# Grouped 3x7 convolution correlation and dilated 1x1-convolution mean, combined by maximum

A Trainium2 kernel in raw Bass, and a series of changes to it. Each change is traced through the code, then its result is given.

Each call of `image(n, ...)` runs the convolution phase of image n (except in the last call) together with the finishing phase of image n-1 (except in the first), eight images in all, with a `Fori` over pairs in the middle. The tensor engine convolves into `ps_conv`, transposes `y_sb` and `t1`, contracts them into `ps_a`, which is the first 256 columns of bank 0 of `ps_p7`, and then forms each output half in `ps_p7` and `ps_t13`. The scalar engine makes the float32r high parts other than `aT_hi` and the relu, the vector engine makes the low parts, box sums and final maximum, and gpsimd forms `t1` and `t2` from `xn`. The sync engine loads two parities of `xn` and stores two slots of `out_sb`. All ordering between engines is by hand-written counting semaphores, with eight halves or four chunks counted per image.

## The reference

~~~python
import numpy as np
import jax
import jax.numpy as jnp
def _softmax(x, axis=-1):
    return jax.nn.softmax(x, axis=axis)
def _gelu(x):
    return jax.nn.gelu(x, approximate=True)
def _silu(x):
    return jax.nn.silu(x)
def _sigmoid(x):
    return jax.nn.sigmoid(x)
def _layernorm(x, axis=-1, eps=1e-5):
    m = jnp.mean(x, axis=axis, keepdims=True)
    v = jnp.var(x, axis=axis, keepdims=True)
    return (x - m) / jnp.sqrt(v + eps)
def _scatter_add(tgt, idx, src, axis=0):
    return tgt.at[idx].add(src)
def _segment_sum(src, seg, n):
    return jax.ops.segment_sum(src, seg, n)
kernel_name = 'mk_conv_seq_d1_conv_nchw128_aab832'
def setup_inputs(seed: int = 0):
    np.random.seed(seed)
    _w = jnp.asarray
    def _rec_inputs():
        import jax
        import jax.numpy as jnp
        _gk = jax.random.key(seed)
        x = -0.0002928 + 1 * jax.random.normal(jax.random.fold_in(_gk, 1), (8, 128, 64, 64), jnp.float32)
        return x
    x = _rec_inputs()
    def _L0_conv_setup():
        import math
        import jax, jax.numpy as jnp
        import numpy as np
        def _unfold(x, kh, kw, dh, dw, ph, pw):
            n, c, h, w = x.shape
            xp = jnp.pad(x, ((0, 0), (0, 0), (ph, ph), (pw, pw)))
            patches = jnp.stack([xp[:, :, i * dh:i * dh + h, j * dw:j * dw + w] for i in range(kh) for j in range(kw)], axis=2)
            return patches
        key = jax.random.key(seed)
        k1, k2, k3, k4 = jax.random.split(key, 4)
        n, c, h, w = (8, 128, 64, 64)
        x = jax.random.normal(k1, (n, c, h, w), dtype=jnp.float32)
        p1_w = 0.1 * jax.random.normal(k2, (1, c, h, 1), dtype=jnp.float32)
        p7_w = jax.random.normal(k3, (c, c), dtype=jnp.float32) / np.sqrt(c)
        p10_w = jax.random.normal(k4, (c * 21, c // 4), dtype=jnp.float32) / np.sqrt(c // 4)
        return {'x': x, 'p1_w': p1_w, 'p7_w': p7_w, 'p10_w': p10_w}
    _L0_conv_all = _L0_conv_setup()
    _L0_conv_in = {k: v for k, v in _L0_conv_all.items() if k in ('p1_w', 'p7_w', 'p10_w', )}
    del _L0_conv_all
    return {
        "x": x,
        "L0_conv_p1_w": _L0_conv_in["p1_w"],
        "L0_conv_p7_w": _L0_conv_in["p7_w"],
        "L0_conv_p10_w": _L0_conv_in["p10_w"],
    }
def reference(x, L0_conv_p1_w, L0_conv_p7_w, L0_conv_p10_w):
    import jax
    import jax.numpy as jnp
    def _L0_conv_ref(x, p1_w, p7_w, p10_w):
        import math
        import jax, jax.numpy as jnp
        import numpy as np
        def _unfold(x, kh, kw, dh, dw, ph, pw):
            n, c, h, w = x.shape
            xp = jnp.pad(x, ((0, 0), (0, 0), (ph, ph), (pw, pw)))
            patches = jnp.stack([xp[:, :, i * dh:i * dh + h, j * dw:j * dw + w] for i in range(kh) for j in range(kw)], axis=2)
            return patches
        n, c, h, w = x.shape
        g = 4
        t1 = p1_w * x
        t2 = x + t1
        t4 = jax.nn.relu(x)
        t5 = _unfold(x, 3, 7, 1, 1, 1, 3)
        t7 = jnp.einsum('oc,nchw->nohw', p7_w, t4)
        t8 = _unfold(t7, 1, 5, 1, 3, 0, 6)
        t9 = x[:, :, None] - t8
        xg = t2.reshape(n, g, c // g, h, w)
        wg = p10_w.reshape(g, c * 21 // g, c // g)
        t10 = jnp.einsum('ngihw,goi->ngohw', xg, wg).reshape(n, c * 21, h, w)
        t1f = t1.reshape(n, c, h * w)
        t5f = t5.reshape(n, c * 21, h * w)
        t11 = jnp.einsum('nck,nmk->ncm', t1f, t5f) / math.sqrt(h * w)
        t12 = t9.mean(2)
        t13 = jnp.einsum('ncm,nmk->nck', t11, t10.reshape(n, c * 21, h * w))
        t13 = t13.reshape(n, c, h, w) / math.sqrt(c * 21)
        return jnp.maximum(t13, t12)
    def _gn(v, G=32, eps=1e-5):
        B_, C_, H_, W_ = v.shape
        g = v.reshape(B_, G, C_ // G, H_, W_)
        m = jnp.mean(g, axis=(2, 3, 4), keepdims=True)
        s = jnp.var(g, axis=(2, 3, 4), keepdims=True)
        return ((g - m) / jnp.sqrt(s + eps)).reshape(v.shape)
    def _ln_c(v, eps=1e-6):
        m = jnp.mean(v, axis=1, keepdims=True)
        s = jnp.var(v, axis=1, keepdims=True)
        return (v - m) / jnp.sqrt(s + eps)
    def _ln_t(v, eps=1e-5):
        m = jnp.mean(v, axis=-1, keepdims=True)
        s = jnp.var(v, axis=-1, keepdims=True)
        return (v - m) / jnp.sqrt(s + eps)
    def _to_tokens(v):
        B_, C_, H_, W_ = v.shape
        return v.reshape(B_, C_, H_ * W_).transpose(0, 2, 1)
    def _from_tokens(t, like):
        B_, C_, H_, W_ = like.shape
        return t.transpose(0, 2, 1).reshape(B_, C_, H_, W_)
    x = _L0_conv_ref(x, L0_conv_p1_w, L0_conv_p7_w, L0_conv_p10_w)
    return x
_drawn_inputs = setup_inputs
def setup_inputs(seed=0):
    import zlib
    import numpy as np
    out = dict(_drawn_inputs(seed))
    spreads = {}
    factors = {}
    for name, (base, spread) in spreads.items():
        noise = np.random.default_rng([zlib.crc32(name.encode()), seed]).standard_normal(out[name].shape)
        drawn = base * np.exp(spread * noise) if base else spread * noise
        out[name] = jnp.asarray(drawn.astype(out[name].dtype))
    for name, factor in factors.items():
        out[name] = (out[name] * factor).astype(out[name].dtype)
    return out
~~~

## The kernel

This version passes the check below.

~~~python
from contextlib import ExitStack
import concourse.bass as bass
from concourse import mybir
P = 128
N_IMG, C, H, W = 8, 128, 64, 64
GROUPS = 4
CG = C // GROUPS
KH, KW = 3, 7
TAPS = KH * KW
PIX = H * W
HALF = 512
ROWS, COLS = 16, 32
UNITS = 8
FS = 4
BH, BW = 33, 35
XG = BH * BW
JH, JW = 2, 4
LO, RB_W = 3, 38
PS_W = 35
SCALE = 1.0 / ((H * W) ** 0.5 * (C * TAPS) ** 0.5)
FIFTH = -1.0 / 5.0
F32 = mybir.dt.float32
F32R = mybir.dt.float32r
ALU = mybir.AluOpType
ACT = mybir.ActivationFunctionType
EXTRAS = {
    0: [], 1: [],
    2: [("T", 0), ("F", 0), ("T", 1)],
    3: [("T", 2), ("F", 1), ("T", 3)],
    4: [("F", 2), ("T", 4), ("F", 3)],
    5: [("T", 5), ("F", 4), ("T", 6)],
    6: [("F", 5), ("T", 7), ("F", 6)],
    7: [("F", 7)],
}
def conv_seq_kernel(nc, x_nat, x_conv, p1, p7T, p10, ident_in, out):
    with ExitStack() as ctx:
        def sb(name, shape, dt=F32):
            return ctx.enter_context(nc.sbuf_tensor(name, shape, dt))
        def psum(name, shape):
            return ctx.enter_context(nc.psum_tensor(name, shape, F32))
        def sem(name):
            return ctx.enter_context(nc.semaphore(name))
        conv_w_hi = sb("conv_w_hi", [P, GROUPS, JH, JW, P], F32R)
        conv_w_lo = sb("conv_w_lo", [P, GROUPS, JH, JW, P], F32R)
        p7_raw = sb("p7_raw", [P, P])
        p7_hi = sb("p7_hi", [P, P], F32R)
        p7_lo = sb("p7_lo", [P, P], F32R)
        ident = sb("ident", [P, P])
        p1_sb = sb("p1_sb", [P, H])
        p1_plus = sb("p1_plus", [P, H])
        xg_raw = sb("xg_raw", [P, 2, XG])
        xg_hi = sb("xg_hi", [P, 2, XG], F32R)
        xg_lo = sb("xg_lo", [P, 2, XG], F32R)
        xn = sb("xn", [P, 2, FS, 2 * HALF])
        t1 = sb("t1", [P, 2, HALF])
        t1T = sb("t1T", [P, 2, 4, 4, 2, P], F32R)
        y_sb = sb("y_sb", [P, 2, HALF])
        yT_hi = sb("yT_hi", [P, 2, 4, 4, GROUPS * CG], F32R)
        yT_lo = sb("yT_lo", [P, 2, 4, 4, GROUPS * CG], F32R)
        a_cross = sb("a_cross", [P, P])
        aT = sb("aT", [P, P])
        aT_hi = sb("aT_hi", [P, P], F32R)
        aT_lo = sb("aT_lo", [P, P], F32R)
        relu_pad = sb("relu_pad", [P, 2, ROWS, RB_W])
        pair_sum = sb("pair_sum", [P, 2, ROWS, PS_W])
        box = sb("box", [P, 2, ROWS, COLS])
        box_hi = sb("box_hi", [P, 2, HALF], F32R)
        box_lo = sb("box_lo", [P, 2, HALF], F32R)
        t2 = sb("t2", [P, 2, HALF])
        t2_hi = sb("t2_hi", [P, 2, HALF], F32R)
        t2_lo = sb("t2_lo", [P, 2, HALF], F32R)
        out_sb = sb("out_sb", [P, 2, HALF])
        w_raw = xn[:, 1, :, :].rearrange("p f k -> p (f k)")[:, 0:GROUPS * TAPS * CG]
        w_hi = yT_hi[:].rearrange("p q t r m -> p (q t r m)")[:, 0:GROUPS * TAPS * CG]
        w_lo = yT_lo[:].rearrange("p q t r m -> p (q t r m)")[:, 0:GROUPS * TAPS * CG]
        ps_conv = psum("ps_conv", [P, 2, HALF])
        ps_y = psum("ps_y", [P, HALF])
        ps_t = psum("ps_t", [P, HALF])
        ps_p7 = psum("ps_p7", [P, 2, HALF])
        ps_t13 = psum("ps_t13", [P, 2, HALF])
        ps_a = ps_p7[:, 0, 0:2 * P]
        w_loaded = sem("w_loaded")
        small_loaded = sem("small_loaded")
        xg_loaded = [sem(f"xg_loaded{i}") for i in range(2)]
        xn_loaded = [[sem(f"xn_loaded{p}{f}") for f in range(FS)] for p in range(2)]
        w_zeroed = sem("w_zeroed")
        w_hi_ready = sem("w_hi_ready")
        w_lo_ready = sem("w_lo_ready")
        w_placed = sem("w_placed")
        p1_plus_ready = sem("p1_plus_ready")
        p7h_ready = sem("p7h_ready")
        p7l_ready = sem("p7l_ready")
        relu_zeroed = sem("relu_zeroed")
        xh_ready = sem("xh_ready")
        xl_ready = sem("xl_ready")
        conv_done = sem("conv_done")
        y_copied = sem("y_copied")
        ytr_done = sem("ytr_done")
        yth_ready = sem("yth_ready")
        ytl_ready = sem("ytl_ready")
        t1_ready = sem("t1_ready")
        ttr_done = sem("ttr_done")
        tth_ready = sem("tth_ready")
        ttl_ready = sem("ttl_ready")
        a_done = sem("a_done")
        a_cross_ready = sem("a_cross_ready")
        aT_steps = sem("aT_steps")
        relu_ready = sem("relu_ready")
        box_steps = sem("box_steps")
        boxh_ready = sem("boxh_ready")
        boxl_ready = sem("boxl_ready")
        t2_ready = sem("t2_ready")
        t2h_ready = sem("t2h_ready")
        t2l_ready = sem("t2l_ready")
        p7_done = sem("p7_done")
        t13_done = sem("t13_done")
        base_ready = sem("base_ready")
        out_ready = sem("out_ready")
        stored = [sem(f"stored{i}") for i in range(2)]
        AT_STEPS = 3
        BOX_STEPS = 4
        W_PLACE_ENGINES = 3
        def wait(eng, s, value):
            if not (isinstance(value, int) and value <= 0):
                eng.wait_ge(s, value)
        def images(eng, run):
            run(0, 0, 0, True, False)
            with eng.Fori(0, (N_IMG - 2) // 2) as i:
                run(2 * i + 1, i, 1, True, True)
                run(2 * i + 2, i + 1, 0, True, True)
            run(N_IMG - 1, (N_IMG - 1) // 2, 1, True, True)
            run(N_IMG, N_IMG // 2, 0, False, True)
        block = ctx.enter_context(nc.Block())
        @block.sync
        def _(sp):
            def load_group(n, kk, g):
                wait(sp, xh_ready, 4 * n + g - 1)
                wait(sp, xl_ready, 4 * n + g - 1)
                sp.dma_start(xg_raw[:, g % 2, :], x_conv[n, g, :, :]).then_inc(xg_loaded[g % 2], 16)
            def load_chunk(n, par, f, before):
                if before is not None:
                    sp.wait_ge(out_ready, 8 * before + 2 * f + 2)
                sp.dma_start(xn[:, par, f, :], x_nat[n, :, f, :]).then_inc(xn_loaded[par][f], 16)
            def store(n, h):
                wait(sp, out_ready, 8 * n + h + 1)
                sp.dma_start(out[n, :, h // 2, (h % 2) * HALF:(h % 2 + 1) * HALF],
                             out_sb[:, h % 2, :]).then_inc(stored[h % 2], 16)
            w_src = p10.rearrange("(g c t) i -> c g (t i)", g=GROUPS, t=TAPS)
            for b in range(4):
                sp.dma_start(w_raw[CG * b:CG * (b + 1), :].rearrange("p (g m) -> p g m", g=GROUPS),
                             w_src).then_inc(w_loaded, 16)
            load_group(0, 0, 0)
            sp.dma_start(p1_sb[:], p1).then_inc(small_loaded, 16)
            sp.dma_start(ident[:], ident_in).then_inc(small_loaded, 16)
            sp.dma_start(p7_raw[:], p7T).then_inc(small_loaded, 16)
            load_group(0, 0, 1)
            for f in range(FS):
                load_chunk(0, 0, f, None)
            def image(n, k, par, conv, fin):
                more = not isinstance(n, int) or n < N_IMG - 1
                if isinstance(n, int) and n == 0:
                    wait(sp, w_hi_ready, 1)
                    wait(sp, w_lo_ready, 1)
                if conv:
                    load_group(n, 0, 2)
                    load_group(n, 0, 3)
                if more:
                    load_group(n + 1, 0, 0)
                if fin:
                    store(n - 1, 0)
                if more:
                    load_group(n + 1, 0, 1)
                if fin:
                    store(n - 1, 1)
                for f in range(FS):
                    if more:
                        load_chunk(n + 1, 1 - par, f, n - 1 if fin else None)
                    if fin and f < FS - 1:
                        store(n - 1, 2 * f + 2)
                        store(n - 1, 2 * f + 3)
            images(sp, image)
            for s in stored:
                sp.wait_ge(s, 16 * 4 * N_IMG)
        @block.gpsimd
        def _(pool):
            nc.gpsimd.memset(conv_w_hi[:].bitcast(F32), 0.0).then_inc(w_zeroed, 1)
            nc.gpsimd.memset(conv_w_lo[:].bitcast(F32), 0.0).then_inc(w_zeroed, 1)
            nc.gpsimd.memset(relu_pad[:], 0.0).then_inc(relu_zeroed, 1)
            def by_rows(src, f):
                return src[:, ROWS * f:ROWS * (f + 1)].unsqueeze(2).broadcast_to([P, ROWS, COLS])
            def half_of(par, h):
                return xn[:, par, h // 2, (h % 2) * HALF:(h % 2 + 1) * HALF].rearrange("p (a b) -> p a b", a=ROWS)
            def t1_half(n, k, par, h):
                wait(pool, ttr_done, 8 * n + h - 1)
                pool.wait_ge(xn_loaded[par][h // 2], 16 * k + 16)
                nc.gpsimd.tensor_tensor(t1[:, h % 2, :].rearrange("p (a b) -> p a b", a=ROWS),
                                        half_of(par, h), by_rows(p1_sb, h // 2), ALU.mult).then_inc(t1_ready, 1)
            def t2_half(m, par, h):
                wait(pool, t2h_ready, 8 * m + max(h - 1, 0))
                wait(pool, t2l_ready, 8 * m + max(h - 1, 0))
                nc.gpsimd.tensor_tensor(t2[:, h % 2, :].rearrange("p (a b) -> p a b", a=ROWS),
                                        half_of(par, h), by_rows(p1_plus, h // 2), ALU.mult).then_inc(t2_ready, 1)
            pool.wait_ge(small_loaded, 48)
            pool.wait_ge(p1_plus_ready, 1)
            def image(n, k, par, conv, fin):
                for kind, h in (("t2", 0), ("t2", 1), ("t1", 0), ("t1", 1), ("t1", 2), ("t2", 2), ("t1", 3),
                                ("t2", 3), ("t1", 4), ("t2", 4), ("t2", 5), ("t1", 5), ("t1", 6), ("t2", 6),
                                ("t1", 7), ("t2", 7)):
                    if kind == "t1" and conv:
                        t1_half(n, k, par, h)
                    if kind == "t2" and fin:
                        t2_half(n - 1, 1 - par, h)
            images(pool, image)
        @block.scalar
        def _(act):
            def copy(dst, src):
                return nc.scalar.activation(dst, src, ACT.Copy)
            def split_group(n, s, kk):
                act.wait_ge(xg_loaded[s], 16 * kk + 16)
                copy(xg_hi[:, s, :], xg_raw[:, s, :]).then_inc(xh_ready, 1)
            def relu(m, k, par, f):
                wait(act, box_steps, BOX_STEPS * (4 * m + f))
                act.wait_ge(xn_loaded[par][f], 16 * k + 16)
                nc.scalar.activation(relu_pad[:, :, :, LO:LO + COLS],
                                     xn[:, par, f, :].rearrange("p (w a b) -> p w a b", w=2, a=ROWS),
                                     ACT.Relu).then_inc(relu_ready, 1)
            def prepare(m, h):
                wait(act, t13_done, 8 * m + max(h - 1, 0))
                act.wait_ge(box_steps, BOX_STEPS * (4 * m + h // 2 + 1))
                copy(box_hi[:, h % 2, :], box[:, h % 2, :, :].rearrange("p a b -> p (a b)")).then_inc(boxh_ready, 1)
                act.wait_ge(t2_ready, 8 * m + h + 1)
                copy(t2_hi[:, h % 2, :], t2[:, h % 2, :]).then_inc(t2h_ready, 1)
            def y_high(idx, u):
                wait(act, ytr_done, idx + 1)
                copy(yT_hi[:, u % 2, :, :, CG * (u // 2):CG * (u // 2 + 1)],
                     ps_y[:].rearrange("p (t r i) -> p t r i", t=4, r=4)).then_inc(yth_ready, 1)
            act.wait_ge(w_loaded, 64)
            copy(w_hi, w_raw).then_inc(w_hi_ready, 1)
            act.wait_ge(small_loaded, 48)
            copy(p7_hi[:], p7_raw[:]).then_inc(p7h_ready, 1)
            split_group(0, 0, 0)
            act.wait_ge(w_zeroed, 2)
            act.wait_ge(w_hi_ready, 1)
            place_blocks(nc, copy, conv_w_hi, w_hi, 0, w_placed)
            split_group(0, 1, 0)
            act.wait_ge(relu_zeroed, 1)
            def image(n, k, par, conv, fin):
                for u in range(UNITS):
                    if conv:
                        act.wait_ge(conv_done, 8 * n + u + 1)
                        wait(act, ytr_done, 8 * n + u - 1)
                        copy(y_sb[:, u % 2, :], ps_conv[:, u % 2, :]).then_inc(y_copied, 1)
                    if u == 0:
                        if fin:
                            y_high(8 * n - 1, UNITS - 1)
                            m, mk, mpar = n - 1, k - 1 + par, 1 - par
                            relu(m, mk, mpar, 0)
                            prepare(m, 0)
                            prepare(m, 1)
                            relu(m, mk, mpar, 1)
                    if u == 1 and fin:
                        act.wait_ge(a_done, n)
                        nc.scalar.activation(a_cross[:], ps_a[:, P:2 * P], ACT.Copy,
                                             scale=SCALE).then_inc(a_cross_ready, 1)
                    if u > 0 and conv:
                        y_high(8 * n + u - 1, u - 1)
                    for kind, h in EXTRAS[u]:
                        if kind == "T" and conv:
                            act.wait_ge(ttr_done, 8 * n + h + 1)
                            q, r = h // 2 % 2, h // 4 * 2 + h % 2
                            copy(t1T[:, q, :, r, 0, :],
                                 ps_t[:].rearrange("p (t c) -> p t c", t=4)).then_inc(tth_ready, 1)
                        if kind == "F" and fin and h + 2 < 8:
                            prepare(m, h + 2)
                    if u in (2, 4) and fin:
                        relu(m, mk, mpar, u // 2 + 1)
                    if u % 2 and conv:
                        g = u // 2 + 2
                        if g < GROUPS or not isinstance(n, int) or n < N_IMG - 1:
                            split_group(n, g % 2, 2 * n + g // 2)
            images(act, image)
        @block.vector
        def _(dve):
            def low(dst, exact, high):
                return nc.vector.tensor_tensor(dst, exact, high.bitcast(F32), ALU.subtract)
            def split_group(idx, s):
                dve.wait_ge(xh_ready, idx + 1)
                low(xg_lo[:, s, :], xg_raw[:, s, :], xg_hi[:, s, :]).then_inc(xl_ready, 1)
            def box_sums(m, f):
                base = BOX_STEPS * (4 * m + f)
                dve.wait_ge(relu_ready, 4 * m + f + 1)
                nc.vector.tensor_tensor(pair_sum[:, 0], relu_pad[:, 0, :, 0:PS_W],
                                        relu_pad[:, 1, :, 1:1 + PS_W], ALU.add).then_inc(box_steps, 1)
                nc.vector.tensor_tensor(pair_sum[:, 1], relu_pad[:, 1, :, 0:PS_W],
                                        relu_pad[:, 0, :, 2:2 + PS_W], ALU.add).then_inc(box_steps, 1)
                wait(dve, boxh_ready, 8 * m + 2 * f)
                wait(dve, boxl_ready, 8 * m + 2 * f)
                dve.wait_ge(box_steps, base + 2)
                nc.vector.tensor_tensor(box[:], pair_sum[:, :, :, 0:COLS],
                                        pair_sum[:, :, :, LO:LO + COLS], ALU.add).then_inc(box_steps, 1)
                dve.wait_ge(box_steps, base + 3)
                nc.vector.tensor_tensor(box[:], box[:], relu_pad[:, :, :, 2 * LO:2 * LO + COLS],
                                        ALU.add).then_inc(box_steps, 1)
            def prepare(m, h):
                dve.wait_ge(boxh_ready, 8 * m + h + 1)
                low(box_lo[:, h % 2, :], box[:, h % 2, :, :].rearrange("p a b -> p (a b)"),
                    box_hi[:, h % 2, :]).then_inc(boxl_ready, 1)
                dve.wait_ge(t2h_ready, 8 * m + h + 1)
                low(t2_lo[:, h % 2, :], t2[:, h % 2, :], t2_hi[:, h % 2, :]).then_inc(t2l_ready, 1)
            def y_low(idx, u):
                dve.wait_ge(yth_ready, idx + 1)
                high = yT_hi[:, u % 2, :, :, CG * (u // 2):CG * (u // 2 + 1)]
                low(yT_lo[:, u % 2, :, :, CG * (u // 2):CG * (u // 2 + 1)],
                    ps_y[:].rearrange("p (t r i) -> p t r i", t=4, r=4), high).then_inc(ytl_ready, 1)
            def output_half(m, h, par):
                dve.wait_ge(p7_done, 8 * m + h + 1)
                wait(dve, stored[h % 2], 16 * (4 * m + h // 2))
                nc.vector.scalar_tensor_tensor(
                    out=out_sb[:, h % 2, :], in0=ps_p7[:, h % 2, :], scalar=FIFTH,
                    in1=xn[:, par, h // 2, (h % 2) * HALF:(h % 2 + 1) * HALF],
                    op0=ALU.mult, op1=ALU.add).then_inc(base_ready, 1)
                dve.wait_ge(t13_done, 8 * m + h + 1)
                dve.wait_ge(base_ready, 8 * m + h + 1)
                nc.vector.tensor_tensor(out_sb[:, h % 2, :], ps_t13[:, h % 2, :], out_sb[:, h % 2, :],
                                        ALU.max).then_inc(out_ready, 1)
            dve.wait_ge(small_loaded, 48)
            nc.vector.tensor_scalar_add(p1_plus[:], p1_sb[:], 1.0).then_inc(p1_plus_ready, 1)
            dve.wait_ge(w_hi_ready, 1)
            low(w_lo, w_raw, w_hi).then_inc(w_lo_ready, 1)
            dve.wait_ge(p7h_ready, 1)
            low(p7_lo[:], p7_raw[:], p7_hi[:]).then_inc(p7l_ready, 1)
            split_group(0, 0)
            dve.wait_ge(w_zeroed, 2)
            dve.wait_ge(w_lo_ready, 1)
            place_blocks(nc, nc.vector.tensor_copy, conv_w_lo, w_lo, 0, w_placed)
            split_group(1, 1)
            def image(n, k, par, conv, fin):
                m, mpar = n - 1, 1 - par
                for u in range(UNITS):
                    if u == 0 and fin:
                        y_low(8 * n - 1, UNITS - 1)
                        box_sums(m, 0)
                        prepare(m, 0)
                        prepare(m, 1)
                    if u == 1 and fin:
                        dve.wait_ge(a_cross_ready, n)
                        nc.vector.scalar_tensor_tensor(
                            out=aT[:], in0=ps_a[:, 0:P], scalar=SCALE, in1=a_cross[:],
                            op0=ALU.mult, op1=ALU.add).then_inc(aT_steps, 1)
                        dve.wait_ge(aT_steps, AT_STEPS * m + 1)
                        nc.vector.tensor_copy(aT_hi[:], aT[:]).then_inc(aT_steps, 1)
                        dve.wait_ge(aT_steps, AT_STEPS * m + 2)
                        low(aT_lo[:], aT[:], aT_hi[:]).then_inc(aT_steps, 1)
                    if u > 0 and conv:
                        y_low(8 * n + u - 1, u - 1)
                    if u == 1 and fin:
                        box_sums(m, 1)
                    for kind, h in EXTRAS[u]:
                        if kind == "T" and conv:
                            dve.wait_ge(tth_ready, 8 * n + h + 1)
                            q, r = h // 2 % 2, h // 4 * 2 + h % 2
                            low(t1T[:, q, :, r, 1, :], ps_t[:].rearrange("p (t c) -> p t c", t=4),
                                t1T[:, q, :, r, 0, :]).then_inc(ttl_ready, 1)
                        if kind == "F" and fin:
                            output_half(m, h, mpar)
                            if h + 2 < 8:
                                prepare(m, h + 2)
                    if u in (3, 4) and fin:
                        box_sums(m, u - 1)
                    if u % 2 and conv:
                        g = u // 2 + 2
                        if g < GROUPS or not isinstance(n, int) or n < N_IMG - 1:
                            dve.wait_ge(conv_done, 8 * n + u + 1)
                            split_group(4 * n + g, g % 2)
            images(dve, image)
        @block.tensor
        def _(pe):
            def products(dst, w_parts, x_parts, start, stop):
                (wh, wl), (xh, xl) = w_parts, x_parts
                nc.tensor.matmul(dst, wh, xh, start=start, stop=False)
                nc.tensor.matmul(dst, wh, xl, start=False, stop=False)
                return nc.tensor.matmul(dst, wl, xh, start=False, stop=stop)
            def conv_unit(n, u):
                g, q = u // 2, u % 2
                pe.wait_ge(xh_ready, 4 * n + g + 1)
                pe.wait_ge(xl_ready, 4 * n + g + 1)
                wait(pe, y_copied, 8 * n + u - 1)
                xs = [part[:, g % 2, :].rearrange("p (a b) -> p a b", a=BH) for part in (xg_hi, xg_lo)]
                for jh in range(JH):
                    for jw in range(JW):
                        view = [x[:, q * ROWS + jh:q * ROWS + jh + ROWS, jw:jw + COLS] for x in xs]
                        last = products(ps_conv[:, q, :].rearrange("p (a b) -> p a b", a=ROWS),
                                        (conv_w_hi[:, g, jh, jw, :], conv_w_lo[:, g, jh, jw, :]), view,
                                        start=(jh == 0 and jw == 0), stop=(jh == JH - 1 and jw == JW - 1))
                last.then_inc(conv_done, 1)
            def transpose_y(idx, u):
                pe.wait_ge(y_copied, idx + 1)
                wait(pe, ytl_ready, idx)
                wait(pe, yth_ready, idx)
                for t in range(4):
                    last = nc.tensor.transpose(ps_y[:, P * t:P * (t + 1)],
                                               y_sb[:, u % 2, P * t:P * (t + 1)], ident[:])
                last.then_inc(ytr_done, 1)
            def transpose_t1(idx, h):
                pe.wait_ge(t1_ready, idx + 1)
                wait(pe, ttl_ready, idx)
                wait(pe, tth_ready, idx)
                for t in range(4):
                    last = nc.tensor.transpose(ps_t[:, P * t:P * (t + 1)],
                                               t1[:, h % 2, P * t:P * (t + 1)], ident[:])
                last.then_inc(ttr_done, 1)
            def y_times_t1(m):
                wait(pe, out_ready, 8 * m)
                pe.wait_ge(yth_ready, 8 * m + 8)
                pe.wait_ge(ytl_ready, 8 * m + 8)
                pe.wait_ge(tth_ready, 8 * m + 8)
                pe.wait_ge(ttl_ready, 8 * m + 8)
                tiles = [(q, t, r) for q in range(2) for t in range(4) for r in range(4)]
                for i, (q, t, r) in enumerate(tiles):
                    nc.tensor.matmul(ps_a[:, :], yT_hi[:, q, t, r, :],
                                     t1T[:, q, t, r, :, :].rearrange("p s c -> p (s c)"),
                                     start=(i == 0), stop=False)
                    last = nc.tensor.matmul(ps_a[:, P:2 * P], yT_lo[:, q, t, r, :], t1T[:, q, t, r, 0, :],
                                            start=False, stop=(i == len(tiles) - 1))
                last.then_inc(a_done, 1)
            def output_half(m, h):
                s = h % 2
                pe.wait_ge(boxh_ready, 8 * m + h + 1)
                pe.wait_ge(boxl_ready, 8 * m + h + 1)
                if h >= 2:
                    pe.wait_ge(out_ready, 8 * m + h - 1)
                pe.wait_ge(aT_steps, AT_STEPS * m + AT_STEPS)
                products(ps_p7[:, s, :], (p7_hi[:], p7_lo[:]), (box_hi[:, s, :], box_lo[:, s, :]),
                         True, True).then_inc(p7_done, 1)
                pe.wait_ge(t2h_ready, 8 * m + h + 1)
                pe.wait_ge(t2l_ready, 8 * m + h + 1)
                products(ps_t13[:, s, :], (aT_hi[:], aT_lo[:]), (t2_hi[:, s, :], t2_lo[:, s, :]),
                         True, True).then_inc(t13_done, 1)
            pe.wait_ge(w_placed, 2)
            pe.wait_ge(p7h_ready, 1)
            pe.wait_ge(p7l_ready, 1)
            pe.wait_ge(small_loaded, 48)
            def image(n, k, par, conv, fin):
                for u in range(UNITS):
                    if conv:
                        conv_unit(n, u)
                    if u == 0 and fin:
                        transpose_y(8 * n - 1, UNITS - 1)
                    if u == 1 and fin:
                        y_times_t1(n - 1)
                    if u > 0 and conv:
                        transpose_y(8 * n + u - 1, u - 1)
                    for kind, h in EXTRAS[u]:
                        if kind == "T" and conv:
                            transpose_t1(8 * n + h, h)
                        if kind == "F" and fin:
                            output_half(n - 1, h)
            images(pe, image)
def place_blocks(nc, copy, blocks, taps, first, done):
    src = taps.rearrange("p (g t i) -> p g t i", g=GROUPS, t=TAPS)
    last = None
    for b in range(4):
        u, v = b // 2, b % 2
        for r in range(4):
            rh, rw = r // 2, r % 2
            js = [j for j in range(JW) if 0 <= 2 * j + v - rw < KW]
            for jh in range(JH):
                dh = 2 * jh + u - rh
                if not 0 <= dh < KH:
                    continue
                lo = KW * dh + 2 * js[0] + v - rw
                last = copy(blocks[CG * b:CG * (b + 1), :, jh, js[0]:js[-1] + 1, CG * r:CG * (r + 1)],
                            src[CG * b:CG * (b + 1), :, lo:lo + 2 * len(js) - 1:2, :])
    last.then_inc(done, 1)
def kernel(**inputs):
    import numpy as np
    import concourse.bacc as bacc
    from concourse.bass_utils import run_bass_kernel_spmd
    x = np.asarray(inputs["x"])
    p1 = np.asarray(inputs["L0_conv_p1_w"])
    p7 = np.asarray(inputs["L0_conv_p7_w"])
    p10 = np.asarray(inputs["L0_conv_p10_w"])
    x_nat = np.ascontiguousarray(
        x.reshape(N_IMG, C, 2, ROWS, 2, COLS, 2).transpose(0, 1, 4, 2, 6, 3, 5)).reshape(N_IMG, C, FS, 2 * HALF)
    xp = np.pad(x, ((0, 0), (0, 0), (1, 1), (3, 3)))
    x_conv = np.ascontiguousarray(
        xp.reshape(N_IMG, GROUPS, CG, BH, 2, BW, 2).transpose(0, 1, 4, 6, 2, 3, 5)).reshape(N_IMG, GROUPS, P, XG)
    arrays = {
        "x_nat": x_nat,
        "x_conv": x_conv,
        "p1": np.ascontiguousarray(p1.reshape(C, H // 2, 2).transpose(0, 2, 1)).reshape(C, H),
        "p7T": np.ascontiguousarray(p7.T),
        "p10": np.ascontiguousarray(p10),
        "identity": np.eye(P, dtype=np.float32),
    }
    nc = bacc.Bacc("TRN2", target_bir_lowering=False, num_devices=1)
    args = [nc.dram_tensor(name, a.shape, F32, kind="ExternalInput").ap() for name, a in arrays.items()]
    out = nc.dram_tensor("out", (N_IMG, C, FS, 2 * HALF), F32, kind="ExternalOutput").ap()
    conv_seq_kernel(nc, *args, out)
    result = run_bass_kernel_spmd(nc, [arrays], core_ids=[0]).results[0]["out"]
    return np.ascontiguousarray(
        result.reshape(N_IMG, C, 2, 2, 2, ROWS, COLS).transpose(0, 1, 3, 5, 2, 6, 4)).reshape(N_IMG, C, H, W)
~~~

## The check

Each version is built for the chip and then run in the instruction-level simulator with its race detector on. The run must end, and the outputs must be finite and agree with the reference within bounds. A version can fail by a data race (a PSUM bank conflict among them), a semaphore race, a deadlock, NaN or inf, wrong values, a read of memory that it has not written, or a refusal by the build. The simulator fills memory that was never written with NaN and refuses most reads of bytes that still belong to an earlier tile.

## Change 1, to the kernel above

~~~diff
--- before.py
+++ after.py
@@ -293,8 +293,9 @@
                                         relu_pad[:, 1, :, 1:1 + PS_W], ALU.add).then_inc(box_steps, 1)
                 nc.vector.tensor_tensor(pair_sum[:, 1], relu_pad[:, 1, :, 0:PS_W],
                                         relu_pad[:, 0, :, 2:2 + PS_W], ALU.add).then_inc(box_steps, 1)
-                wait(dve, boxh_ready, 8 * m + 2 * f)
-                wait(dve, boxl_ready, 8 * m + 2 * f)
+                if f:
+                    dve.wait_ge(boxh_ready, 8 * m + 2 * f)
+                    dve.wait_ge(boxl_ready, 8 * m + 2 * f)
                 dve.wait_ge(box_steps, base + 2)
                 nc.vector.tensor_tensor(box[:], pair_sum[:, :, :, 0:COLS],
                                         pair_sum[:, :, :, LO:LO + COLS], ALU.add).then_inc(box_steps, 1)
~~~

The change makes `box_sums` wait on `boxh_ready` and `boxl_ready` before writing `box` only when `f` is nonzero, leaving the first sum of each image without those two waits. Two things are to be checked: whether the scalar engine's copies of the previous image's `box` into `box_hi` have ended before that write, and whether the `box_lo` subtractions that read the same `box` have ended too.

`box` is written by the third and fourth vector instructions of `box_sums`. The scalar engine reads it in `copy(box_hi[:, h % 2, :], ...)` and raises `boxh_ready` once per half, eight times per image. The vector engine's own `prepare(m - 1, 7)` contains `dve.wait_ge(boxh_ready, 8 * m + h + 1)`, which for that image and half is 8(m-1)+8 = 8m. It is issued with ("F", 5) in unit 6, ahead of `box_sums(m, 0)` in unit 0 of the next image. The vector engine has therefore already seen the count that the dropped wait named, and all copies of the previous image have ended.

The `box_lo` subtractions run on the vector engine and raise `boxl_ready`. The tensor engine's `output_half(m - 1, 7)` waits for `boxl_ready` at 8m before the products that raise `p7_done` to 8m. The vector engine's own `output_half` for that half, at ("F", 7) in unit 7, waits for `p7_done` at 8m. Passing it means that every subtraction has ended.

For m = 0 the old thresholds were 0, and f = 1, 2, 3 keep their waits.

Verdict: it passes the check.

Result: the version passed the check.

## Change 2, to the kernel above

~~~diff
--- before.py
+++ after.py
@@ -139,7 +139,9 @@
                 sp.dma_start(xg_raw[:, g % 2, :], x_conv[n, g, :, :]).then_inc(xg_loaded[g % 2], 16)
             def load_chunk(n, par, f, before):
                 if before is not None:
-                    sp.wait_ge(out_ready, 8 * before + 2 * f + 2)
+                    wait(sp, base_ready, 8 * before + 2 * f + 2)
+                    wait(sp, t2_ready, 8 * before + 2 * f + 2)
+                    wait(sp, relu_ready, 4 * before + f + 1)
                 sp.dma_start(xn[:, par, f, :], x_nat[n, :, f, :]).then_inc(xn_loaded[par][f], 16)
             def store(n, h):
                 wait(sp, out_ready, 8 * n + h + 1)
~~~

The change replaces the `out_ready` wait in `load_chunk` with waits on `base_ready`, `t2_ready` and `relu_ready`. Two things are to be checked: whether these three semaphores together cover every read of the `xn` chunk being overwritten, those of `t1_half` included, and whether the awaited counts, computed from `before` and `f`, belong to the image and both halves held in that chunk.

Four places read chunk f of image `before`: `relu` on the scalar engine, `t1_half` and `t2_half` on gpsimd, and the `scalar_tensor_tensor` of `output_half` on the vector engine. The last raises `base_ready`, `t2_half` raises `t2_ready` and `relu` raises `relu_ready`, each on the reading instruction itself. The `t1` reads lie behind `base_ready`: that instruction waits for `p7_done`, whose products wait for the image's `aT_steps`. These follow `a_done`, which `y_times_t1` raises after `tth_ready` at 8m+8, itself behind `ttr_done` and `t1_ready` at 8m+8. All four readers are covered.

`load_chunk(n + 1, 1 - par, f, n - 1)` overwrites parity `1 - par`, which holds image n-1, the value passed as `before`. `base_ready` and `t2_ready` rise eight times per image in the order h = 0 to 7, so `8 * before + 2 * f + 2` includes halves 2f and 2f+1. `relu_ready` rises four times per image in chunk order, so `4 * before + f + 1` includes chunk f. The lowest threshold is 1, so `wait` skips none. The counts belong to the chunk being replaced.

Verdict: it passes the check.

Result: the version passed the check.

## Change 3, on top of change 1

~~~diff
--- before.py
+++ after.py
@@ -145,6 +145,8 @@
                 wait(sp, out_ready, 8 * n + h + 1)
                 sp.dma_start(out[n, :, h // 2, (h % 2) * HALF:(h % 2 + 1) * HALF],
                              out_sb[:, h % 2, :]).then_inc(stored[h % 2], 16)
+            for s in stored:
+                sp.sem_inc(s, 16)
             w_src = p10.rearrange("(g c t) i -> c g (t i)", g=GROUPS, t=TAPS)
             for b in range(4):
                 sp.dma_start(w_raw[CG * b:CG * (b + 1), :].rearrange("p (g m) -> p g m", g=GROUPS),
@@ -180,7 +182,7 @@
                         store(n - 1, 2 * f + 3)
             images(sp, image)
             for s in stored:
-                sp.wait_ge(s, 16 * 4 * N_IMG)
+                sp.wait_ge(s, 16 * 4 * N_IMG + 16)
         @block.gpsimd
         def _(pool):
             nc.gpsimd.memset(conv_w_hi[:].bitcast(F32), 0.0).then_inc(w_zeroed, 1)
@@ -196,8 +198,11 @@
                 nc.gpsimd.tensor_tensor(t1[:, h % 2, :].rearrange("p (a b) -> p a b", a=ROWS),
                                         half_of(par, h), by_rows(p1_sb, h // 2), ALU.mult).then_inc(t1_ready, 1)
             def t2_half(m, par, h):
-                wait(pool, t2h_ready, 8 * m + max(h - 1, 0))
-                wait(pool, t2l_ready, 8 * m + max(h - 1, 0))
+                if h >= 2:
+                    pool.wait_ge(t2h_ready, 8 * m + h - 1)
+                    pool.wait_ge(t2l_ready, 8 * m + h - 1)
+                else:
+                    pool.wait_ge(ytr_done, 8 * m + 8)
                 nc.gpsimd.tensor_tensor(t2[:, h % 2, :].rearrange("p (a b) -> p a b", a=ROWS),
                                         half_of(par, h), by_rows(p1_plus, h // 2), ALU.mult).then_inc(t2_ready, 1)
             pool.wait_ge(small_loaded, 48)
@@ -219,7 +224,8 @@
                 act.wait_ge(xg_loaded[s], 16 * kk + 16)
                 copy(xg_hi[:, s, :], xg_raw[:, s, :]).then_inc(xh_ready, 1)
             def relu(m, k, par, f):
-                wait(act, box_steps, BOX_STEPS * (4 * m + f))
+                if f:
+                    act.wait_ge(box_steps, BOX_STEPS * (4 * m + f))
                 act.wait_ge(xn_loaded[par][f], 16 * k + 16)
                 nc.scalar.activation(relu_pad[:, :, :, LO:LO + COLS],
                                      xn[:, par, f, :].rearrange("p (w a b) -> p w a b", w=2, a=ROWS),
@@ -411,7 +417,6 @@
                                                t1[:, h % 2, P * t:P * (t + 1)], ident[:])
                 last.then_inc(ttr_done, 1)
             def y_times_t1(m):
-                wait(pe, out_ready, 8 * m)
                 pe.wait_ge(yth_ready, 8 * m + 8)
                 pe.wait_ge(ytl_ready, 8 * m + 8)
                 pe.wait_ge(tth_ready, 8 * m + 8)
~~~

The change adds 16 to each `stored` semaphore at the start, raises the final wait, makes the early `t2_half` calls wait on `ytr_done`, and drops waits in `relu` and `y_times_t1`. Two things are to be checked: whether `y_times_t1` writes `ps_a` only after the vector engine's last read of `ps_p7`, and whether the `stored` wait in `output_half` guarantees that the earlier store has finished reading `out_sb`.

`ps_a` lies in `ps_p7[:, 0, :]`. The vector instruction that reads `ps_p7` raises `base_ready`, and `output_half` for image m-1 and h = 7 waits for `base_ready` at 8m before its maximum. `y_low` for idx 8m+7 is issued after that, in unit 0 of image m+1, and raises `ytl_ready` to 8m+8. `y_times_t1(m)` waits for exactly that count, so its writes follow the last read without the dropped wait.

`sp.sem_inc(s, 16)` puts each `stored` semaphore at 16 before any store. `store(0, 0)` reads `out_sb[:, 0, :]` and lifts `stored[0]` from 16 to 32. The next writer of that slot is the vector engine's `output_half` with m = 0 and h = 2, whose line `wait(dve, stored[h % 2], 16 * (4 * m + h // 2))` asks for 16. That count was there from the start.

Its other wait, `p7_done` at 3, is raised by products that wait for `boxh_ready`, `boxl_ready`, `aT_steps` and `out_ready` at 1. The last is the same signal that releases `store(0, 0)`, and none of the four follows the end of that store. Nothing orders the write after the store's read, so the vector engine can overwrite `out_sb` while the DMA still reads it.

Verdict: it fails with a data race.

Result: the version failed with a data race.

~~~text
RaceCondition: Single-core race (core 0)
WRITE(out_sb) without proper synchronization with prior op READ(out_sb) that updates stored0 to 32, but this WRITE only waited on stored0 >= 0. The prior op is SDMA packets on HWDGE queue of SP (qSPDynamicHW) engines 0,1,2,3,4,5,6,7,8,9,10,11,12,13,14,15 (#24 on engine 0).
Prior Instruction I-138 :  SP DMACopy out=[dt.float32@out_set:R[SP_tmp_136][[4096, 128], [1, 512]], R64[SP_bcreg1_lo:SP_bcreg1_hi]] in=[dt.float32@out_sb_set:[[1024, 128], [1, 512]], R64[SP_bcreg1_lo:SP_bcreg1_hi]] queue=qSPDynamicHW mode=Copy oob_is_err=True cce_op=AluOpType.bypass single_packet=False ant_dge_precooked=True  update:S[stored0]+=16
[cut]
~~~

## Change 4, to the kernel above

~~~diff
--- before.py
+++ after.py
@@ -225,7 +225,8 @@
                                      xn[:, par, f, :].rearrange("p (w a b) -> p w a b", w=2, a=ROWS),
                                      ACT.Relu).then_inc(relu_ready, 1)
             def prepare(m, h):
-                wait(act, t13_done, 8 * m + max(h - 1, 0))
+                if h >= 2:
+                    act.wait_ge(t13_done, 8 * m + h - 1)
                 act.wait_ge(box_steps, BOX_STEPS * (4 * m + h // 2 + 1))
                 copy(box_hi[:, h % 2, :], box[:, h % 2, :, :].rearrange("p a b -> p (a b)")).then_inc(boxh_ready, 1)
                 act.wait_ge(t2_ready, 8 * m + h + 1)
~~~

The change makes the scalar engine's `prepare` wait on `t13_done` only for `h >= 2`, so the first two halves of each image go without it. Two things are to be checked: whether the tensor engine's last products of the previous image have read `box_hi` and `t2_hi` before they are overwritten, and whether the vector engine's `low` reads of those buffers have ended by then.

The last tensor-engine reads of `box_hi` and `t2_hi` for image m-1 are the products of `output_half(m - 1, 6)` and `output_half(m - 1, 7)`, which end at `t13_done` 8m. The scalar engine's `prepare(m, 0)` and `prepare(m, 1)` still hold `act.wait_ge(box_steps, BOX_STEPS * (4 * m + h // 2 + 1))`, which is 16m+4. Only the fourth instruction of `box_sums(m, 0)` brings `box_steps` to that value. The vector engine issues it in unit 0 of image m+1, after its own `output_half` for (m-1, 7) in unit 7 has passed `dve.wait_ge(t13_done, 8 * m + h + 1)`, which is 8m there. The products have therefore read both slots before either copy starts.

The `low` reads of `box_hi` and `t2_hi` raise `boxl_ready` and `t2l_ready`. The tensor engine waits for both at 8m inside `output_half(m - 1, 7)`, before the products that raise `t13_done` to 8m. The same `box_steps` wait thus stands behind those reads too.

For h >= 2 the threshold 8m+h-1 is unchanged, and for m = 0 no earlier image has used the buffers.

Verdict: it passes the check.

Result: the version passed the check.

## Change 5, on top of change 1

~~~diff
--- before.py
+++ after.py
@@ -145,6 +145,8 @@
                 wait(sp, out_ready, 8 * n + h + 1)
                 sp.dma_start(out[n, :, h // 2, (h % 2) * HALF:(h % 2 + 1) * HALF],
                              out_sb[:, h % 2, :]).then_inc(stored[h % 2], 16)
+            for s in stored:
+                sp.sem_inc(s, 16)
             w_src = p10.rearrange("(g c t) i -> c g (t i)", g=GROUPS, t=TAPS)
             for b in range(4):
                 sp.dma_start(w_raw[CG * b:CG * (b + 1), :].rearrange("p (g m) -> p g m", g=GROUPS),
@@ -180,7 +182,7 @@
                         store(n - 1, 2 * f + 3)
             images(sp, image)
             for s in stored:
-                sp.wait_ge(s, 16 * 4 * N_IMG)
+                sp.wait_ge(s, 16 * 4 * N_IMG + 16)
         @block.gpsimd
         def _(pool):
             nc.gpsimd.memset(conv_w_hi[:].bitcast(F32), 0.0).then_inc(w_zeroed, 1)
@@ -196,8 +198,11 @@
                 nc.gpsimd.tensor_tensor(t1[:, h % 2, :].rearrange("p (a b) -> p a b", a=ROWS),
                                         half_of(par, h), by_rows(p1_sb, h // 2), ALU.mult).then_inc(t1_ready, 1)
             def t2_half(m, par, h):
-                wait(pool, t2h_ready, 8 * m + max(h - 1, 0))
-                wait(pool, t2l_ready, 8 * m + max(h - 1, 0))
+                if h >= 2:
+                    pool.wait_ge(t2h_ready, 8 * m + h - 1)
+                    pool.wait_ge(t2l_ready, 8 * m + h - 1)
+                else:
+                    pool.wait_ge(ytr_done, 8 * m + 8)
                 nc.gpsimd.tensor_tensor(t2[:, h % 2, :].rearrange("p (a b) -> p a b", a=ROWS),
                                         half_of(par, h), by_rows(p1_plus, h // 2), ALU.mult).then_inc(t2_ready, 1)
             pool.wait_ge(small_loaded, 48)
@@ -315,7 +320,7 @@
                     ps_y[:].rearrange("p (t r i) -> p t r i", t=4, r=4), high).then_inc(ytl_ready, 1)
             def output_half(m, h, par):
                 dve.wait_ge(p7_done, 8 * m + h + 1)
-                wait(dve, stored[h % 2], 16 * (4 * m + h // 2))
+                dve.wait_ge(stored[h % 2], 16 * (4 * m + h // 2) + 16)
                 nc.vector.scalar_tensor_tensor(
                     out=out_sb[:, h % 2, :], in0=ps_p7[:, h % 2, :], scalar=FIFTH,
                     in1=xn[:, par, h // 2, (h % 2) * HALF:(h % 2 + 1) * HALF],
@@ -411,7 +416,6 @@
                                                t1[:, h % 2, P * t:P * (t + 1)], ident[:])
                 last.then_inc(ttr_done, 1)
             def y_times_t1(m):
-                wait(pe, out_ready, 8 * m)
                 pe.wait_ge(yth_ready, 8 * m + 8)
                 pe.wait_ge(ytl_ready, 8 * m + 8)
                 pe.wait_ge(tth_ready, 8 * m + 8)
~~~

The change adds 16 to each `stored` semaphore at the start, raises the waits on it, makes the early `t2_half` calls wait on `ytr_done`, and drops the `out_ready` wait in `y_times_t1`. Two things are to be checked: whether every `stored` threshold still stands for the stores it must cover, and whether `y_times_t1` writes `ps_a` only after the vector engine's last read of `ps_p7`.

Each `stored` semaphore starts at 16 through `sp.sem_inc(s, 16)`, and every store on its slot adds 16. Before `output_half(m, h, par)` writes slot h % 2, `4 * m + h // 2` stores have used that slot. The wait `16 * (4 * m + h // 2) + 16` is the start value plus all of them, the latest included. For m = 0 and h < 2 it is 16, with no store to cover. The closing wait is 16 * 32 + 16 = 528, the start value plus all 32 stores.

`ps_a` lies in `ps_p7[:, 0, :]`, and the instruction that reads `ps_p7` raises `base_ready`. The vector engine passes `base_ready` at 8m in `output_half` for (m-1, 7), and only afterwards issues `y_low` for idx 8m+7, which brings `ytl_ready` to 8m+8. `y_times_t1(m)` waits for that count, so its writes follow the reads.

`ytr_done` at 8m+8 comes from a transpose issued after the tensor engine's `output_half(m - 1, 7)` waited for `t2h_ready` and `t2l_ready` at 8m, so `t2` is free for both early halves.

Verdict: it passes the check.

Result: the version passed the check.
